# A change to a kernel

A Trainium2 kernel in Tile for eight cores. Each change is traced through the code before it is run; then its result is given, and at the end why.

## The inputs

From the reference program:

~~~python
kernel_name = 'mk_conv_preact_d2_conv_nchw32_a29c12'
~~~

The reference program's inputs, by name, type and shape, before any split over the cores:

~~~text
x: bfloat16 [16, 32, 256, 256]
L0_conv_w_c1: bfloat16 [8, 32]
L0_conv_w_c2: bfloat16 [128, 8]
L0_conv_weight1: bfloat16 [4, 32, 32, 3, 3]
L0_conv_weight2: bfloat16 [4, 32, 32, 3, 3]
L0_conv_weight3: bfloat16 [4, 32, 32, 3, 3]
L1_conv_weight: bfloat16 [32, 32, 64, 64]
L1_conv_bias: bfloat16 [32, 1, 1]
~~~

## The kernel

This version passes the check below.

~~~python
import numpy as np
from concourse import mybir, bass
from concourse.bass import RemoteDMATransfer, Dst
from concourse.libnrt import PhysicalAddress, get_dma_mask_from_physical, logical_to_physical_core_id
from concourse.kernels.custom_comms.mesh import tile_mesh_alltoall_device
BF = mybir.dt.bfloat16
F32 = mybir.dt.float32
ALU = mybir.AluOpType
ACTF = mybir.ActivationFunctionType
AX = mybir.AxisListType
GROUPS = [list(range(8))]
WP = 260
NI = 2
def input_shard_spec():
    return {"x": (("core_a", "core_b", "hbm"), None, None, None)}
def _tables():
    t = {}
    cm = np.arange(128) % 32
    p2 = np.arange(128) % 32
    t["a1"] = np.concatenate(
        [(p2[:, None] // 2 == cm[None, :] // 2) / 8.0, (p2[:, None] == cm[None, :]) / 4.0], 1)
    t["id128"] = np.eye(128)
    t["i4"] = (p2[:, None] == np.arange(32)[None, :]) * 1.0
    t["m4"] = (np.arange(128)[:, None] // 32 == np.arange(4)[None, :]) * 1.0
    k = np.arange(64)
    kh = (k // 8) * 8 + (k % 2) * 4 + (k % 8) // 2 + 96
    kw = np.arange(64) + 96
    h = np.arange(256)
    ah = 2 * np.pi * ((h[:, None] * kh[None, :]) % 256) / 256
    bw = 2 * np.pi * ((h[:, None] * kw[None, :]) % 256) / 256
    f1 = np.concatenate([np.cos(ah), np.sin(ah)], 1)
    t["f1"] = f1.reshape(128, 2, 128).reshape(128, 256)
    f2c = np.concatenate([np.cos(bw), np.sin(bw)], 1)
    f2s = np.concatenate([-np.sin(bw), np.cos(bw)], 1)
    f2 = np.stack([f2c, f2s], 1).reshape(2, 128, 2, 128)
    t["f2"] = f2.transpose(1, 0, 2, 3).reshape(128, 512)
    cb = np.stack([np.cos(bw) + np.sin(bw), np.cos(bw) - np.sin(bw)], 0)
    t["cb"] = cb.transpose(2, 0, 1).reshape(64, 512)
    g = np.stack([np.cos(ah), np.sin(ah)], 0).reshape(2, 128, 2, 64)
    t["gm"] = g.transpose(0, 3, 2, 1).reshape(128, 256)
    return {n: np.ascontiguousarray(a, dtype=np.float32) for n, a in t.items()}
def kernel(tc, ins, outs):
    nc = tc.nc
    x, out = ins["x"], outs[0]
    w5 = ins["L1_conv_weight"]
    V, S, G, T = nc.vector, nc.scalar, nc.gpsimd, nc.tensor
    pid = nc.sync.partition_id()
    with tc.tile_pool(name="dram", bufs=1, space=bass.MemoryType.DRAM) as dp, \
         tc.tile_pool(name="sb", bufs=1) as sp, \
         tc.tile_pool(name="psc", bufs=3, space=bass.MemoryType.PSUM) as psc, \
         tc.tile_pool(name="psl", bufs=2, space=bass.MemoryType.PSUM) as psl:
        def conv_ps():
            return psc.tile([128, 4, 256], F32, name="cps", tag="cps")
        def l1_ps():
            return psl.tile([128, 512], F32, name="lps", tag="lps")
        raws = {}
        def load_chunk(i, q, engines):
            h = q // 2
            if q % 2 == 0:
                raws[i, h] = sp.tile([128, 32, WP], BF, name="raw", tag="big", bufs=4)
            t = raws[i, h]
            v = x[i].rearrange("c (m g) w -> g c m w", g=4)
            o = (q % 2) * 16
            for g in range(4):
                engines[g % len(engines)].dma_start(
                    out=t[32 * g:32 * g + 32, o:o + 16, 2:258], in_=v[g, :, q * 16:q * 16 + 16, :])
        for q in range(4):
            load_chunk(0, q, [nc.sync])
        dum = sp.tile([128, 2], F32, name="dum")
        V.memset(dum[:], 1.0)
        S.activation(dum[:, 1:2], dum[:, 0:1], ACTF.Sqrt)
        tab = {n: nc.inline_tensor(a, name="tab_" + n) for n, a in _tables().items()}
        def const(n, dt, shape):
            t = sp.tile(shape, dt, name="c_" + n)
            G.dma_start(t[:], tab[n][:])
            return t
        a1 = const("a1", F32, [128, 256])
        wc1b = sp.tile([32, 8], BF, name="wc1b")
        G.dma_start(out=wc1b[:], in_=ins["L0_conv_w_c1"].rearrange("k c -> c k"))
        wc2b = sp.tile([8, 4, 32], BF, name="wc2b")
        wc2v = ins["L0_conv_w_c2"].rearrange("(o e) k -> k e o", e=4)
        for e in range(4):
            G.dma_start(out=wc2b[:, e, :], in_=wc2v[:, e, :])
        m4 = const("m4", F32, [128, 4])
        i4 = const("i4", BF, [128, 32])
        wnat = []
        for ci, nm in enumerate(("L0_conv_weight1", "L0_conv_weight2", "L0_conv_weight3")):
            t = sp.tile([128, 288], BF, name=f"wnat{ci}")
            nc.sync.dma_start(out=t[:], in_=ins[nm].rearrange("e o c a b -> (e o) (c a b)"))
            wnat.append(t)
        biasb = sp.tile([128, 1], BF, name="biasb")
        for g in range(4):
            nc.sync.dma_start(out=biasb[32 * g:32 * g + 32, :], in_=ins["L1_conv_bias"].rearrange("o a b -> o (a b)"))
        Z = sp.tile([128, 260], BF, name="Z")
        V.memset(Z[:], 0.0)
        def ring(n, r):
            t = sp.tile([128, r, WP], BF, name=n)
            if n != "xB":
                G.memset(t[:, :, 0:2], 0.0)
                G.memset(t[:, :, 258:260], 0.0)
            return t
        xB, g1, d1, g2, d2 = ring("xB", 8), ring("g1", 12), ring("d1", 12), ring("g2", 8), ring("d2", 12)
        Wc = [sp.tile([128, 3, 3, 2, 32], BF, name=f"Wc{i}") for i in range(NI)]
        for i in range(NI):
            G.memset(Wc[i][:], 0.0)
        f1 = const("f1", BF, [128, 256])
        f2 = const("f2", BF, [128, 512])
        id128 = const("id128", BF, [128, 128])
        cb = const("cb", BF, [64, 512])
        gm = const("gm", BF, [128, 256])
        ND, NA = 20, 4
        bnst = [sp.tile([128, 32, 6], F32, name=f"bnst{i}") for i in range(NI)]
        acc = [sp.tile([128, 2, 4], F32, name=f"acc{i}") for i in range(NI)]
        def stats_dve(i, q, k):
            t, o = raws[i, q // 2], (q % 2) * 16
            V.bn_stats(bnst[i][:, q * 5 + k, :], t[:, o + 2 * k:o + 2 * k + 2, 2:258])
        def stats_act(i, q):
            t, o = raws[i, q // 2], (q % 2) * 16
            src = t[:, o + 10:o + 16, 2:258]
            j1 = sp.tile([128, 6, 256], BF, name="junk", tag="recv1")
            S.activation(j1[:], src, ACTF.Copy, accum_out=acc[i][:, 0, q:q + 1])
            S.activation(j1[:], src, ACTF.Square, accum_out=acc[i][:, 1, q:q + 1])
        gns, cbias = [], []
        def rsqrt(a):
            V.tensor_scalar(a, a, 1e-5, None, ALU.add)
            S.activation(a, a, ACTF.Sqrt)
            S.activation(dum[:, 1:2], dum[:, 0:1], ACTF.Exp)
            V.reciprocal(a, a)
        def weights(i):
            mv = sp.tile([128, 2], F32, name=f"mv{i}")
            V.bn_aggr(mv[:], bnst[i][:, 0:ND, :])
            s2 = sp.tile([128, 2], F32, name=f"s2_{i}")
            sa = sp.tile([128, 2], F32, name=f"sa_{i}")
            V.reduce_sum(sa[:], acc[i][:], axis=AX.X)
            V.tensor_tensor(s2[:, 1:2], mv[:, 0:1], mv[:, 0:1], ALU.mult)
            V.tensor_tensor(s2[:, 1:2], s2[:, 1:2], mv[:, 1:2], ALU.add)
            V.tensor_copy(s2[:, 0:1], mv[:, 0:1])
            V.tensor_scalar(s2[:], s2[:], 40.0 / 64.0, None, ALU.mult)
            V.scalar_tensor_tensor(s2[:], sa[:], 1.0 / 16384.0, s2[:], ALU.mult, ALU.add)
            ps = l1_ps()
            T.matmul(ps[:, 0:2], a1[:, 0:128], s2[:], start=True, stop=True)
            T.matmul(ps[:, 2:3], a1[:, 128:256], s2[:, 0:1], start=True, stop=True)
            gs = sp.tile([128, 3], F32, name=f"gs{i}")
            V.tensor_copy(gs[:], ps[:, 0:3])
            gn = sp.tile([128, 2], F32, name=f"gn{i}")
            gap = sp.tile([128, 1], F32, name=f"gap{i}")
            V.tensor_copy(gn[:, 0:1], gs[:, 0:1])
            V.tensor_tensor(gn[:, 1:2], gs[:, 0:1], gs[:, 0:1], ALU.mult)
            V.tensor_tensor(gn[:, 1:2], gs[:, 1:2], gn[:, 1:2], ALU.subtract)
            rsqrt(gn[:, 1:2])
            V.tensor_scalar(gap[:], gs[:, 2:3], gn[:, 0:1], gn[:, 1:2], ALU.subtract, ALU.mult)
            gns.append(gn)
            ps2 = l1_ps()
            T.matmul(ps2[0:8, 0:1], wc1[:], gap[0:32, :], start=True, stop=True)
            hT = sp.tile([8, 1], F32, name=f"hT{i}")
            V.tensor_scalar(hT[:], ps2[0:8, 0:1], 0.0, None, ALU.max)
            ps3 = l1_ps()
            for g in range(4):
                for e in range(4):
                    T.matmul(ps3[32 * g:32 * g + 32, e:e + 1], wc2[:, e], hT[:], start=True, stop=True)
            mx = sp.tile([128, 1], F32, name=f"mx{i}")
            V.reduce_max(mx[:], ps3[:, 0:4], axis=AX.X)
            lg = sp.tile([128, 4], F32, name=f"lg{i}")
            V.tensor_scalar(lg[:], ps3[:, 0:4], mx[:], None, ALU.subtract)
            ex = sp.tile([128, 4], F32, name=f"ex{i}")
            sm = sp.tile([128, 1], F32, name=f"sm{i}")
            S.activation(ex[:], lg[:], ACTF.Exp, scale=1.0 / 30.0)
            for h in range(2):
                zv = Z[:, 0:64].rearrange("p (j w) -> p j w", w=2)
                V.tensor_scalar(raws[i, h][:, :, 0:2], zv, gn[:, 0:1], None, ALU.add)
                V.tensor_scalar(raws[i, h][:, :, 258:260], zv, gn[:, 0:1], None, ALU.add)
            V.reduce_sum(sm[:], ex[:], axis=AX.X)
            V.reciprocal(sm[:], sm[:])
            V.tensor_tensor(ex[:], ex[:], m4[:], ALU.mult)
            cf = sp.tile([128, 1], F32, name=f"cf{i}")
            V.reduce_sum(cf[:], ex[:], axis=AX.X)
            V.tensor_tensor(cf[:], cf[:], sm[:], ALU.mult)
            D = sp.tile([128, 32], BF, name=f"D{i}")
            V.tensor_scalar(D[:], i4[:], cf[:], None, ALU.mult)
            mb = sp.tile([128, 2], BF, name=f"mb{i}")
            V.tensor_copy(mb[:, 0:1], gn[:, 0:1])
            V.tensor_tensor(mb[:, 1:2], gn[:, 0:1], mb[:, 0:1], ALU.subtract)
            pw = conv_ps()
            for ci in range(3):
                wv = wnat[ci][:].rearrange("p (c k) -> p c k", k=9)
                for r in range(2):
                    for ky in range(3):
                        g = ky + r
                        for kx in range(3):
                            o = (kx * 2 + r) * 32
                            T.matmul(pw[32 * g:32 * g + 32, ci, o:o + 32], wv[:, :, ky * 3 + kx], D[:],
                                     start=True, stop=True)
            pv = pw[:, 0:3, 0:192].rearrange("p i (k r o) -> p i k r o", k=3, r=2)
            for pr, r in ((slice(0, 96), 0), (slice(32, 64), 1), (slice(64, 128), 1)):
                V.tensor_scalar(Wc[i][pr, 0, :, r, :], pv[pr, 0, :, r, :], gn[pr, 1:2], None, ALU.mult)
            for ci in (1, 2):
                for pr, r in ((slice(0, 96), 0), (slice(32, 64), 1), (slice(64, 128), 1)):
                    S.copy(Wc[i][pr, ci, :, r, :], pv[pr, ci, :, r, :])
            pb = l1_ps()
            for half in range(2):
                for dx in range(3):
                    T.matmul(pb[64 * half:64 * half + 64, 0:2], Wc[i][:, 0, dx].rearrange("p r o -> p (r o)"), mb[:],
                             start=(dx == 0), stop=(dx == 2))
            cbi = sp.tile([128, 1], F32, name=f"cbi{i}")
            V.reduce_sum(cbi[:], pb[:, 0:2], axis=AX.X)
            V.tensor_scalar(cbi[:], cbi[:], -1.0, None, ALU.mult)
            cbias.append(cbi)
        for q in range(4):
            for k in range(5):
                stats_dve(0, q, k)
            stats_act(0, q)
        bias = sp.tile([128, 1], F32, name="bias")
        V.tensor_copy(bias[:], biasb[:])
        wc1 = sp.tile([32, 8], F32, name="wc1")
        V.tensor_copy(wc1[:], wc1b[:])
        wc2 = sp.tile([8, 4, 32], F32, name="wc2")
        V.tensor_copy(wc2[:], wc2b[:])
        nbias = sp.tile([128, 1], F32, name="nbias")
        V.tensor_scalar(nbias[:], bias[:], -1.0, None, ALU.mult)
        W2 = sp.tile([128, 4, 64, 64], BF, name="W2")
        G.memset(W2[:], 0.0)
        def build_w2(hf):
            wn = sp.tile([128, 2, 32, 64], BF, name="wn", tag="av")
            for s2 in range(2):
                for s in (2 * hf, 2 * hf + 1):
                    nc.sync.dma_start(out=wn[32 * s2:32 * s2 + 32, s % 2],
                                      in_=w5[:, :, bass.ds(pid * 8 + (4 * s2 + s), 1), :].rearrange("c o x y -> c o (x y)"))
                    if s2 or s:
                        row = 64 - pid * 8 - (4 * s2 + s)
                    else:
                        row = ((8 - pid) % 8) * 8
                    nc.sync.dma_start(out=wn[64 + 32 * s2:96 + 32 * s2, s % 2],
                                      in_=w5[:, :, bass.ds(row, 1), :].rearrange("c o x y -> c o (x y)"))
            for s2 in range(2):
                for s in (2 * hf, 2 * hf + 1):
                    G.tensor_copy(W2[32 * s2:32 * s2 + 32, s, :, 32 * s2:32 * s2 + 32],
                                  wn[32 * s2:32 * s2 + 32, s % 2].rearrange("c o y -> c y o"))
                    pr = slice(64 + 32 * s2, 96 + 32 * s2)
                    sv = wn[pr, s % 2].rearrange("c o y -> c y o")
                    G.tensor_copy(W2[pr, s, 0:1, 32 * s2:32 * s2 + 32], sv[:, 0:1, :])
                    G.tensor_copy(W2[pr, s, 1:64, 32 * s2:32 * s2 + 32], sv[:, 63:0:-1, :])
        def segs(j0, j1, *mods):
            j = j0
            while j < j1:
                n = min([j1 - j] + [m - (j + off) % m for off, m in mods])
                yield j, n
                j += n
        def load_res(i, v):
            xr = sp.tile([128, 8, 256], BF, name="xr", tag="xr", bufs=3)
            vr = x[i][:, 1:253, :].rearrange("c (m g) w -> g c m w", g=4)
            lo, hi = max(8 * v, 1), min(8 * v + 8, 64)
            if hi > lo:
                for g in range(4):
                    nc.sync.dma_start(out=xr[32 * g:32 * g + 32, lo - 8 * v:hi - 8 * v, :],
                                      in_=vr[g, :, lo - 1:hi - 1, :])
            if v == 0:
                nc.sync.dma_start(out=xr[96:128, 0, :], in_=x[i, :, 0, :])
            if v == 8:
                for g in range(3):
                    nc.sync.dma_start(out=xr[32 * g:32 * g + 32, 0, :], in_=x[i, :, 253 + g, :])
            return xr
        def make_xb(i, u):
            lo, hi = max(4 * u, 1), min(4 * u + 4, 65)
            for j, n in segs(lo, hi, (-1, 32)):
                S.copy(xB[0:64, j % 8:j % 8 + n, :], raws[i, (j - 1) // 32][64:128, (j - 1) % 32:(j - 1) % 32 + n, :])
            lo, hi = 4 * u, min(4 * u + 4, 64)
            if hi > lo:
                V.tensor_copy(xB[64:128, lo % 8:lo % 8 + hi - lo, :], raws[i, lo // 32][0:64, lo % 32:lo % 32 + hi - lo, :])
            mean = gns[i][:, 0:1]
            if u == 0:
                V.tensor_scalar(xB[0:64, 0, :], Z[0:64, :], mean[0:64], None, ALU.add)
            if u == 16:
                V.tensor_scalar(xB[64:128, 0, :], Z[64:128, :], mean[64:128], None, ALU.add)
        def mms(i, ci, u, A, B, bmax):
            ps = conv_ps()
            for b in range(2):
                j0 = 4 * u + 2 * b
                if j0 > 64:
                    break
                hi = min(j0 + 2, 65)
                ha, hb = A(max(j0, 1), hi), B(j0, min(hi, bmax + 1))
                for k in range(max(len(ha), len(hb))):
                    for dx in range(3):
                        w = Wc[i][:, ci, dx].rearrange("p r o -> p (r o)")
                        for half, hs in ((0, ha), (1, hb)):
                            if k < len(hs):
                                j, n, t, o = hs[k]
                                T.matmul(ps[64 * half:64 * half + 64, j - 4 * u:j - 4 * u + n, :], w,
                                         t[:, o:o + n, 1 + dx:257 + dx], start=(dx == 0), stop=(dx == 2))
            return ps
        def src_ring(t, r):
            return lambda a, b: [(j, n, t, j % r) for j, n in segs(a, b, (0, r))]
        def src_raw(i):
            return lambda a, b: [(j, n, raws[i, (j - 1) // 32], (j - 1) % 32) for j, n in segs(a, b, (-1, 32))]
        def conv1(i, u):
            ps = mms(i, 0, u, src_raw(i), src_ring(xB, 8), 64)
            cbi = cbias[i]
            def ev(pr, j, n):
                S.activation(g1[pr, j % 12:j % 12 + n, 2:258], ps[pr, j - 4 * u:j - 4 * u + n, :], ACTF.Identity,
                             bias=cbi[pr, :])
            if u == 0:
                ev(slice(0, 128), 1, 3)
                ev(slice(96, 128), 0, 1)
                V.memset(g1[64:96, 0, 2:258], 0.0)
            elif u < 16:
                ev(slice(0, 128), 4 * u, 4)
            else:
                ev(slice(0, 96), 64, 1)
                V.memset(g1[96:128, 64 % 12, 2:258], 0.0)
            if u < 16:
                o = 4 * u % 12
                V.tensor_copy(d1[0:64, o:o + 4, :], g1[64:128, o:o + 4, :])
            for j, n in segs(max(4 * u, 1), min(4 * u + 4, 65), (0, 12), (-1, 12)):
                V.tensor_copy(d1[64:128, (j - 1) % 12:(j - 1) % 12 + n, :], g1[0:64, j % 12:j % 12 + n, :])
        def conv2(i, u):
            ps = mms(i, 1, u, src_ring(g1, 12), src_ring(d1, 12), 63)
            if u == 0:
                S.copy(g2[:, 1:4, 2:258], ps[:, 1:4, :])
                S.copy(g2[64:128, 0, 2:258], ps[64:128, 0, :])
                V.memset(g2[0:64, 0, 2:258], 0.0)
            elif u < 16:
                o = 4 * u % 8
                S.copy(g2[:, o:o + 4, 2:258], ps[:])
            else:
                S.copy(g2[0:64, 0, 2:258], ps[0:64, 0, :])
                V.memset(g2[64:128, 0, 2:258], 0.0)
            for j, n in segs(max(4 * u, 1), min(4 * u + 4, 65), (0, 8), (0, 12)):
                V.tensor_copy(d2[64:128, j % 12:j % 12 + n, :], g2[0:64, j % 8:j % 8 + n, :])
            if u < 16:
                for j, n in segs(4 * u, 4 * u + 4, (0, 8), (1, 12)):
                    V.tensor_copy(d2[0:64, (j + 1) % 12:(j + 1) % 12 + n, :], g2[64:128, j % 8:j % 8 + n, :])
        x1d = [dp.tile([32, 65, 4, 256], BF, name=f"x1d{i}", addr_space="Local") for i in range(NI)]
        st2 = [sp.tile([128, 2, 18], F32, name=f"st2_{i}") for i in range(NI)]
        for i in range(NI):
            G.memset(st2[i][:], 0.0)
        def conv3(i, u, xr):
            ps = mms(i, 2, u, src_ring(d2, 12), src_ring(g2, 8), 64)
            dv = x1d[i][:].rearrange("c j g w -> g c j w")
            o = 4 * (u % 2)
            def add(pr, s, col):
                t = xr[pr, s.start + o:s.stop + o, :]
                V.scalar_tensor_tensor(t, ps[pr, s, :], bias[pr, :], t, ALU.add, ALU.add,
                                       accum_out=st2[i][pr, 0, col:col + 1])
                jk = sp.tile([128, 4, 256], BF, name="jk", tag="jk")
                S.activation(jk[pr, s, :], t, ACTF.Square, bias=nbias[pr, :], accum_out=st2[i][pr, 1, col:col + 1])
            if u == 0:
                add(slice(0, 128), slice(1, 4), 0)
                add(slice(96, 128), slice(0, 1), 17)
            elif u < 16:
                add(slice(0, 128), slice(0, 4), u)
            else:
                add(slice(0, 96), slice(0, 1), 16)
            if u == 1:
                for g in range(4):
                    nc.sync.dma_start(out=dv[g, :, 1:8, :], in_=xr[32 * g:32 * g + 32, 1:8, :])
                nc.sync.dma_start(out=dv[3, :, 0, :], in_=xr[96:128, 0, :])
            elif u == 16:
                for g in range(3):
                    nc.sync.dma_start(out=dv[g, :, 64, :], in_=xr[32 * g:32 * g + 32, 0, :])
            elif u % 2 == 1:
                v = u // 2
                for g in range(4):
                    nc.sync.dma_start(out=dv[g, :, 8 * v:8 * v + 8, :], in_=xr[32 * g:32 * g + 32, :, :])
        x1T = {}
        def load_x1t(i, hc, e):
            if e == 0:
                x1T[i, hc] = sp.tile([128, 16, 2, 256], BF, name="x1T", tag="big", bufs=4)
            src = x1d[i][:].rearrange("c j g w -> c (j g) w")[:, 3:259, :].rearrange("c (p t) w -> p c t w", t=2)
            nc.sync.dma_start(out=x1T[i, hc][16 * e:16 * e + 16], in_=src[16 * e:16 * e + 16, 16 * hc:16 * hc + 16])
        def conv_image(i, hook, piece):
            xrs = {0: load_res(i, 0)}
            make_xb(i, 0)
            for s in range(17 + 3):
                if s < 17:
                    conv1(i, s)
                    if s + 1 < 17:
                        make_xb(i, s + 1)
                piece()
                if 0 <= s - 2 < 17:
                    conv2(i, s - 2)
                piece()
                if 0 <= s - 3 < 17:
                    conv3(i, s - 3, xrs[(s - 3) // 2])
                piece()
                if s % 2 == 0 and s // 2 + 1 <= 8:
                    xrs[s // 2 + 1] = load_res(i, s // 2 + 1)
                done = (s - 4) // 2 if s < 19 else 8
                was = (s - 5) // 2
                if s == 12:
                    for e in range(0, done):
                        load_x1t(i, 0, e)
                elif s > 12:
                    for e in range(was, done):
                        load_x1t(i, 0, e)
                if s == 17:
                    for e in range(0, done):
                        load_x1t(i, 1, e)
                elif s > 17:
                    for e in range(was, done):
                        load_x1t(i, 1, e)
                hook(s)
        r2s = {}
        def gn2(i):
            s2 = sp.tile([128, 2], F32, name=f"s22_{i}")
            V.reduce_sum(s2[:], st2[i][:], axis=AX.X)
            V.tensor_scalar(s2[:], s2[:], 1.0 / 16384.0, None, ALU.mult)
            V.tensor_tensor(s2[:, 0:1], s2[:, 0:1], bias[:], ALU.subtract)
            ps = l1_ps()
            T.matmul(ps[:, 0:2], a1[:, 0:128], s2[:], start=True, stop=True)
            gs = sp.tile([128, 2], F32, name=f"gs2{i}")
            V.tensor_copy(gs[:], ps[:, 0:2])
            r2 = sp.tile([128, 1], F32, name=f"r2{i}")
            V.tensor_tensor(r2[:], gs[:, 0:1], gs[:, 0:1], ALU.mult)
            V.tensor_tensor(r2[:], gs[:, 1:2], r2[:], ALU.subtract)
            rsqrt(r2[:])
            V.tensor_scalar(r2[:], r2[:], 1.0 / 65536.0, None, ALU.mult)
            r2s[i] = r2
        AT, spec, recv1, mixed, recv2, Tp, Vt = ({} for _ in range(7))
        def st1(i, c0):
            if c0 == 0:
                AT[i] = sp.tile([128, 2, 128, 32], BF, name="AT", tag="av")
            xt = x1T[i, c0 // 16]
            ps = l1_ps()
            pv = ps[:].rearrange("p (a c k) -> p a c k", a=2, c=2)
            for wt in range(2):
                for c in range(2):
                    for t in range(2):
                        T.matmul(pv[:, wt, c, :], xt[:, c0 % 16 + c, t, wt * 128:wt * 128 + 128],
                                 f1[:, t * 128:t * 128 + 128], start=(t == 0), stop=(t == 1))
            o = AT[i][:, :, :, c0:c0 + 2]
            iv = pv.rearrange("p a c k -> p a k c")
            if c0 % 4 == 0:
                S.copy(o, iv)
            else:
                V.tensor_copy(o, iv)
        f2v = f2[:].rearrange("p (a b f) -> p a b f", a=2, b=2)
        def st2p(i, q0):
            if q0 == 0:
                spec[i] = sp.tile([128, 8, 256], BF, name="spec", tag="spec")
            ps = l1_ps()
            for q in range(8):
                for e in range(2):
                    n = 0
                    for wt in range(2):
                        for cs in range(2):
                            k0 = cs * 64 + 2 * (q0 + q)
                            T.matmul(ps[64 * e:64 * e + 64, q * 64:q * 64 + 64],
                                     AT[i][:, wt, k0:k0 + 2, :].rearrange("p s c -> p (s c)"),
                                     f2v[:, wt, cs, 64 * e:64 * e + 64], start=(n == 0), stop=(n == 3))
                            n += 1
            o = spec[i][:, q0 // 4:q0 // 4 + 2, :].rearrange("p a f -> p (a f)")
            S.activation(o, ps[:], ACTF.Copy, scale=r2s[i][:])
        def a2a1(i):
            recv1[i] = sp.tile([128, 8, 256], BF, name="recv1", tag="recv1")
            tile_mesh_alltoall_device(tc, recv1[i][:], spec[i][:], replica_groups=GROUPS)
        def mix(i, spl):
            if spl == 0:
                mixed[i] = sp.tile([128, 8, 128], BF, name="mixed", tag="mixed")
            ps = l1_ps()
            pv = ps[:].rearrange("p (k b) -> p k b", k=64)
            for sph in range(2):
                s = spl * 2 + sph
                for kw in range(64):
                    T.matmul(pv[64 * sph:64 * sph + 64, kw, :], W2[:, s, kw, :],
                             recv1[i][:, :, s * 64 + kw], start=True, stop=True)
            V.tensor_copy(mixed[i][:, :, spl * 64:spl * 64 + 64].rearrange("p r f -> p f r"), pv)
        def a2a2(i):
            recv2[i] = sp.tile([128, 8, 128], BF, name="recv2", tag="recv2")
            tile_mesh_alltoall_device(tc, recv2[i][:], mixed[i][:], replica_groups=GROUPS)
        def tpose(i, r0):
            if r0 == 0:
                Tp[i] = sp.tile([64, 64, 32], BF, name="Tp", tag="spec")
            ps = l1_ps()
            for r in range(2):
                for spl in range(2):
                    n = (r * 2 + spl) * 128
                    T.matmul(ps[0:64, n:n + 128], recv2[i][:, r0 + r, spl * 64:spl * 64 + 64], id128[:],
                             start=True, stop=True)
            S.copy(Tp[i][:, r0 * 8:r0 * 8 + 16, :].rearrange("p k o -> p (k o)"), ps[0:64, :])
        def inv_a(i, o0):
            if o0 == 0:
                Vt[i] = sp.tile([128, 32, 256], BF, name="Vt", tag="av")
            ps = l1_ps()
            for o in range(2):
                for v in range(2):
                    T.matmul(ps[64 * v:64 * v + 64, o * 256:o * 256 + 256], Tp[i][:, :, o0 + o],
                             cb[:, v * 256:v * 256 + 256], start=True, stop=True)
            S.copy(Vt[i][:, o0:o0 + 2, :].rearrange("p o w -> p (o w)"), ps[:])
        def inv_b(i, o0, t):
            xt = x1T[i, o0 // 16]
            ps = l1_ps()
            T.matmul(ps[:], gm[:, t * 128:t * 128 + 128],
                     Vt[i][:, o0:o0 + 2, :].rearrange("p o w -> p (o w)"), start=True, stop=True)
            xv = xt[:, o0 % 16:o0 % 16 + 2, t, :]
            V.tensor_tensor(xv, ps[:].rearrange("p (o w) -> p o w", o=2), xv, ALU.add)
        NS = 4
        rbuf = sp.tile([128, NS, 7, 512], BF, name="rbuf")
        oall = out.rearrange("(r i) c (p t) w -> i c p r (t w)", i=NI, t=2)
        oown = out.rearrange("(r i) c (p t) w -> r i p c (t w)", i=NI, t=2)
        def gather(i, c_lo, c_hi):
            def xch(c):
                return x1T[i, c // 16][:, c % 16].rearrange("p t w -> p (t w)")
            with tc.collective(replica_groups=GROUPS, shared_outs=[rbuf[:]], sems=2 * NS, alternate_barrier_sems=True) as cc:
                for arm in tc.SwitchCoreId([mybir.EngineType.Pool], n=128):
                    r = arm.logical % 8
                    phys = [logical_to_physical_core_id(arm.logical - r + s, arm.node_id_4) for s in range(8)]
                    pas = [PhysicalAddress.from_phys(p, node_id=arm.node_id_4) for p in phys]
                    if r == 0:
                        masks = [get_dma_mask_from_physical(arm.pa.phys, p) for p in phys]
                        tot = sum(bin(get_dma_mask_from_physical(p, arm.pa.phys)).count("1") for p in phys[1:])
                        free = 0xffff
                        eng = {}
                        for s in sorted(range(1, 8), key=lambda s: bin(masks[s]).count("1")):
                            e = masks[s] & free
                            eng[s] = e & -e
                            free &= ~eng[s]
                        cc.wait_entry_barrier(synchronizes=[rbuf[:]])
                        def credit(c):
                            k = c % NS
                            sem = cc.sems[NS + k]
                            cc.remote_sem_update(sem, pid=pas[1].pnc, routing_id=pas[1].rid, dma_engine_mask=eng[1],
                                                 release=[rbuf[:, k]])
                            cc.remote_dma_fused([RemoteDMATransfer(
                                dma_engine_mask=eng[s],
                                dst=Dst(rid=pas[s].rid, pnc=pas[s].pnc, write_sem=sem.sem)) for s in range(2, 8)])
                        for c in range(c_lo, c_hi):
                            k = c % NS
                            if c % 4 == 0:
                                nc.gpsimd.dma_start(out=oown[0, i][:, c:c + 4, :],
                                                    in_=x1T[i, c // 16][:, c % 16:c % 16 + 4].rearrange("p c t w -> p c (t w)"))
                            cc.wait_inc(cc.sems[k], tot, acquire=[rbuf[:, k]])
                            nc.gpsimd.dma_start(out=oall[i, c][:, 1:8, :], in_=rbuf[:, k])
                            if c - 1 >= c_lo and c - 1 + NS < c_hi:
                                credit(c - 1)
                    else:
                        mask = get_dma_mask_from_physical(arm.pa.phys, phys[0])
                        for c in range(c_lo, c_hi):
                            k = c % NS
                            if c - NS >= c_lo:
                                cc.wait_inc(cc.sems[NS + k], 1, block_collective=True)
                            cc.remote_dma(rbuf[:, k, r - 1, :], xch(c), remote_sem=cc.sems[k],
                                          pid=pas[0].pnc, routing_id=pas[0].rid, dma_engine_mask=mask)
        weights(0)
        def hook_a(s):
            if s in (0, 2, 4, 6):
                load_chunk(1, s // 2, [nc.sync])
            if s in (1, 8):
                build_w2(s // 8)
            if 3 <= s <= 14:
                q, k = (s - 3) // 3, (s - 3) % 3
                if k < 2:
                    stats_dve(1, q, 2 * k)
                    stats_dve(1, q, 2 * k + 1)
                else:
                    stats_dve(1, q, 4)
                    stats_act(1, q)
            if s == 16:
                weights(1)
        conv_image(0, hook_a, lambda: None)
        slots = [[] for _ in range(60)]
        at = 3
        slots[at].append(lambda: gn2(0))
        for n in range(16):
            slots[at + n // 2].append(lambda n=n: st1(0, 2 * n))
        at += 8
        for n in range(4):
            slots[at + n // 2].append(lambda n=n: st2p(0, 8 * n))
        at += 2
        slots[at].append(lambda: a2a1(0))
        at += 6
        for n in range(2):
            slots[at + n].append(lambda n=n: mix(0, n))
        slots[at + 2].append(lambda: a2a2(0))
        at += 8
        for n in range(4):
            slots[at + n // 2].append(lambda n=n: tpose(0, 2 * n))
        at += 2
        for n in range(16):
            slots[at + n].append(lambda n=n: inv_a(0, 2 * n))
            for t in range(2):
                slots[at + n + 1].append(lambda n=n, t=t: inv_b(0, 2 * n, t))
        slots[at + 17].append(lambda: gather(0, 0, 24))
        assert at + 17 < 60
        turn = iter(slots)
        def piece_b():
            for f in next(turn):
                f()
        conv_image(1, lambda s: None, piece_b)
        gn2(1)
        for n in range(16):
            st1(1, 2 * n)
        for n in range(4):
            st2p(1, 8 * n)
        a2a1(1)
        gather(0, 24, 28)
        mix(1, 0)
        mix(1, 1)
        a2a2(1)
        gather(0, 28, 32)
        for n in range(4):
            tpose(1, 2 * n)
        for n in range(17):
            if n < 16:
                inv_a(1, 2 * n)
            if n:
                inv_b(1, 2 * n - 2, 0)
                inv_b(1, 2 * n - 2, 1)
        gather(1, 0, 32)
~~~

## The check

Each version is built for the chip and then run in the instruction-level simulator with its race detector on. The run must end, and the outputs must be finite and agree with the reference within bounds. A version can fail by a data race, a semaphore race, a deadlock, NaN or inf, wrong values, a read of memory that it has not written, or a refusal by the build. The simulator fills memory that was never written with NaN and refuses most reads of bytes that still belong to an earlier tile. Tile gives a tile its slot at its first write; tiles of one tag take their slots in the order in which the code first writes them, while other ready work may be reordered; a deadlock over slots is found when the kernel is built.

## Change 1, to the kernel above

~~~diff
--- before.py
+++ after.py
@@ -140,6 +140,7 @@
             ps = l1_ps()
             T.matmul(ps[:, 0:2], a1[:, 0:128], s2[:], start=True, stop=True)
             T.matmul(ps[:, 2:3], a1[:, 128:256], s2[:, 0:1], start=True, stop=True)
+            yield
             gs = sp.tile([128, 3], F32, name=f"gs{i}")
             V.tensor_copy(gs[:], ps[:, 0:3])
             gn = sp.tile([128, 2], F32, name=f"gn{i}")
@@ -152,12 +153,14 @@
             gns.append(gn)
             ps2 = l1_ps()
             T.matmul(ps2[0:8, 0:1], wc1[:], gap[0:32, :], start=True, stop=True)
+            yield
             hT = sp.tile([8, 1], F32, name=f"hT{i}")
             V.tensor_scalar(hT[:], ps2[0:8, 0:1], 0.0, None, ALU.max)
             ps3 = l1_ps()
             for g in range(4):
                 for e in range(4):
                     T.matmul(ps3[32 * g:32 * g + 32, e:e + 1], wc2[:, e], hT[:], start=True, stop=True)
+            yield
             mx = sp.tile([128, 1], F32, name=f"mx{i}")
             V.reduce_max(mx[:], ps3[:, 0:4], axis=AX.X)
             lg = sp.tile([128, 4], F32, name=f"lg{i}")
@@ -180,6 +183,7 @@
             mb = sp.tile([128, 2], BF, name=f"mb{i}")
             V.tensor_copy(mb[:, 0:1], gn[:, 0:1])
             V.tensor_tensor(mb[:, 1:2], gn[:, 0:1], mb[:, 0:1], ALU.subtract)
+            yield
             pw = conv_ps()
             for ci in range(3):
                 wv = wnat[ci][:].rearrange("p (c k) -> p c k", k=9)
@@ -196,19 +200,22 @@
             for ci in (1, 2):
                 for pr, r in ((slice(0, 96), 0), (slice(32, 64), 1), (slice(64, 128), 1)):
                     S.copy(Wc[i][pr, ci, :, r, :], pv[pr, ci, :, r, :])
+            yield
             pb = l1_ps()
             for half in range(2):
                 for dx in range(3):
                     T.matmul(pb[64 * half:64 * half + 64, 0:2], Wc[i][:, 0, dx].rearrange("p r o -> p (r o)"), mb[:],
                              start=(dx == 0), stop=(dx == 2))
+            yield
             cbi = sp.tile([128, 1], F32, name=f"cbi{i}")
             V.reduce_sum(cbi[:], pb[:, 0:2], axis=AX.X)
             V.tensor_scalar(cbi[:], cbi[:], -1.0, None, ALU.mult)
             cbias.append(cbi)
-        for q in range(4):
-            for k in range(5):
-                stats_dve(0, q, k)
-            stats_act(0, q)
+        def first_stats():
+            for q in range(4):
+                for k in range(5):
+                    stats_dve(0, q, k)
+                stats_act(0, q)
         bias = sp.tile([128, 1], F32, name="bias")
         V.tensor_copy(bias[:], biasb[:])
         wc1 = sp.tile([32, 8], F32, name="wc1")
@@ -367,38 +374,35 @@
                 x1T[i, hc] = sp.tile([128, 16, 2, 256], BF, name="x1T", tag="big", bufs=4)
             src = x1d[i][:].rearrange("c j g w -> c (j g) w")[:, 3:259, :].rearrange("c (p t) w -> p c t w", t=2)
             nc.sync.dma_start(out=x1T[i, hc][16 * e:16 * e + 16], in_=src[16 * e:16 * e + 16, 16 * hc:16 * hc + 16])
-        def conv_image(i, hook, piece):
-            xrs = {0: load_res(i, 0)}
-            make_xb(i, 0)
-            for s in range(17 + 3):
-                if s < 17:
-                    conv1(i, s)
-                    if s + 1 < 17:
-                        make_xb(i, s + 1)
-                piece()
-                if 0 <= s - 2 < 17:
-                    conv2(i, s - 2)
-                piece()
-                if 0 <= s - 3 < 17:
-                    conv3(i, s - 3, xrs[(s - 3) // 2])
-                piece()
-                if s % 2 == 0 and s // 2 + 1 <= 8:
-                    xrs[s // 2 + 1] = load_res(i, s // 2 + 1)
-                done = (s - 4) // 2 if s < 19 else 8
-                was = (s - 5) // 2
-                if s == 12:
-                    for e in range(0, done):
-                        load_x1t(i, 0, e)
-                elif s > 12:
-                    for e in range(was, done):
-                        load_x1t(i, 0, e)
-                if s == 17:
-                    for e in range(0, done):
-                        load_x1t(i, 1, e)
-                elif s > 17:
-                    for e in range(was, done):
-                        load_x1t(i, 1, e)
-                hook(s)
+        xrs = {}
+        def conv_all(hook, piece):
+            for t in range(17 + 17 + 3):
+                for i in range(NI):
+                    s = t - 17 * i
+                    if not 0 <= s < 20:
+                        continue
+                    if s == 0:
+                        make_xb(i, 0)
+                    if s < 17:
+                        conv1(i, s)
+                        if s + 1 < 17:
+                            make_xb(i, s + 1)
+                        piece()
+                    if 0 <= s - 2 < 17:
+                        conv2(i, s - 2)
+                        piece()
+                    if 0 <= s - 3 < 17:
+                        conv3(i, s - 3, xrs[i, (s - 3) // 2])
+                        piece()
+                    if s % 2 == 1 and s // 2 <= 8:
+                        xrs[i, s // 2] = load_res(i, s // 2)
+                    done = (s - 4) // 2 if s < 19 else 8
+                    was = (s - 5) // 2
+                    for hc, first in ((0, 12), (1, 17)):
+                        if s >= first:
+                            for e in range(0 if s == first else was, done):
+                                load_x1t(i, hc, e)
+                hook(t)
         r2s = {}
         def gn2(i):
             s2 = sp.tile([128, 2], F32, name=f"s22_{i}")
@@ -407,6 +411,7 @@
             V.tensor_tensor(s2[:, 0:1], s2[:, 0:1], bias[:], ALU.subtract)
             ps = l1_ps()
             T.matmul(ps[:, 0:2], a1[:, 0:128], s2[:], start=True, stop=True)
+            yield
             gs = sp.tile([128, 2], F32, name=f"gs2{i}")
             V.tensor_copy(gs[:], ps[:, 0:2])
             r2 = sp.tile([128, 1], F32, name=f"r2{i}")
@@ -540,69 +545,81 @@
                                 cc.wait_inc(cc.sems[NS + k], 1, block_collective=True)
                             cc.remote_dma(rbuf[:, k, r - 1, :], xch(c), remote_sem=cc.sems[k],
                                           pid=pas[0].pnc, routing_id=pas[0].rid, dma_engine_mask=mask)
-        weights(0)
-        def hook_a(s):
-            if s in (0, 2, 4, 6):
-                load_chunk(1, s // 2, [nc.sync])
-            if s in (1, 8):
-                build_w2(s // 8)
-            if 3 <= s <= 14:
-                q, k = (s - 3) // 3, (s - 3) % 3
-                if k < 2:
-                    stats_dve(1, q, 2 * k)
-                    stats_dve(1, q, 2 * k + 1)
-                else:
-                    stats_dve(1, q, 4)
-                    stats_act(1, q)
-            if s == 16:
-                weights(1)
-        conv_image(0, hook_a, lambda: None)
-        slots = [[] for _ in range(60)]
-        at = 3
-        slots[at].append(lambda: gn2(0))
-        for n in range(16):
-            slots[at + n // 2].append(lambda n=n: st1(0, 2 * n))
-        at += 8
-        for n in range(4):
-            slots[at + n // 2].append(lambda n=n: st2p(0, 8 * n))
-        at += 2
-        slots[at].append(lambda: a2a1(0))
-        at += 6
-        for n in range(2):
-            slots[at + n].append(lambda n=n: mix(0, n))
-        slots[at + 2].append(lambda: a2a2(0))
-        at += 8
-        for n in range(4):
-            slots[at + n // 2].append(lambda n=n: tpose(0, 2 * n))
-        at += 2
-        for n in range(16):
-            slots[at + n].append(lambda n=n: inv_a(0, 2 * n))
-            for t in range(2):
-                slots[at + n + 1].append(lambda n=n, t=t: inv_b(0, 2 * n, t))
-        slots[at + 17].append(lambda: gather(0, 0, 24))
-        assert at + 17 < 60
-        turn = iter(slots)
-        def piece_b():
-            for f in next(turn):
-                f()
-        conv_image(1, lambda s: None, piece_b)
-        gn2(1)
-        for n in range(16):
-            st1(1, 2 * n)
-        for n in range(4):
-            st2p(1, 8 * n)
-        a2a1(1)
-        gather(0, 24, 28)
-        mix(1, 0)
-        mix(1, 1)
-        a2a2(1)
-        gather(0, 28, 32)
-        for n in range(4):
-            tpose(1, 2 * n)
-        for n in range(17):
-            if n < 16:
-                inv_a(1, 2 * n)
-            if n:
-                inv_b(1, 2 * n - 2, 0)
-                inv_b(1, 2 * n - 2, 1)
-        gather(1, 0, 32)
+        def schedule():
+            first_stats()
+            for _ in weights(0):
+                pass
+            slots = [[] for _ in range(111)]
+            def put(k, f):
+                slots[k].append(f)
+            w1 = weights(1)
+            for n in range(7):
+                put(34 + 2 * n, lambda: next(w1, None))
+            g2n = gn2(0)
+            at = 63
+            put(at - 2, lambda: next(g2n, None))
+            put(at, lambda: next(g2n, None))
+            for n in range(16):
+                put(at + n // 4, lambda n=n: st1(0, 2 * n))
+            at += 4
+            for n in range(4):
+                put(at + n // 2, lambda n=n: st2p(0, 8 * n))
+            at += 2
+            put(at, lambda: a2a1(0))
+            at += 4
+            for n in range(2):
+                put(at + n, lambda n=n: mix(0, n))
+            put(at + 1, lambda: a2a2(0))
+            at += 6
+            for n in range(4):
+                put(at + n // 2, lambda n=n: tpose(0, 2 * n))
+            at += 2
+            for n in range(17):
+                if n < 16:
+                    put(at + n // 2, lambda n=n: inv_a(0, 2 * n))
+                if n:
+                    for t in range(2):
+                        put(at + n // 2, lambda n=n, t=t: inv_b(0, 2 * n - 2, t))
+            put(at + 9, lambda: gather(0, 0, 26))
+            turn = iter(slots)
+            def piece():
+                for f in next(turn):
+                    f()
+            def hook(t):
+                if t in (0, 2, 4, 6):
+                    load_chunk(1, t // 2, [nc.sync])
+                if t in (1, 8):
+                    build_w2(t // 8)
+                if 3 <= t <= 10:
+                    q, k = (t - 3) // 2, (t - 3) % 2
+                    for n in ((0, 1, 2) if k == 0 else (3, 4)):
+                        stats_dve(1, q, n)
+                    if k:
+                        stats_act(1, q)
+            conv_all(hook, piece)
+            g2n = gn2(1)
+            next(g2n, None)
+            for n in range(16):
+                st1(1, 2 * n)
+                if n == 2:
+                    next(g2n, None)
+            for n in range(4):
+                st2p(1, 8 * n)
+            a2a1(1)
+            gather(0, 26, 29)
+            mix(1, 0)
+            mix(1, 1)
+            a2a2(1)
+            gather(0, 29, 32)
+            for n in range(4):
+                tpose(1, 2 * n)
+            for n in range(17):
+                if n < 16:
+                    inv_a(1, 2 * n)
+                if n:
+                    inv_b(1, 2 * n - 2, 0)
+                    inv_b(1, 2 * n - 2, 1)
+            gather(1, 0, 32)
+        ET = mybir.EngineType
+        with tc.manual_schedule(engines={ET.PE, ET.DVE, ET.Activation, ET.SP}):
+            schedule()
~~~

### Trace

1. The diff, in order.
   - `weights` gains six `yield`s. It touches tags `lps` and `cps`, `Wc`, `gns` and `cbias`.
   - The first statistics move into `first_stats`.
   - `conv_image` becomes `conv_all`, which starts image 1 at t = 17. It touches rings xB/g1/d1/g2/d2, `xr` (now loaded at odd s), `x1T` and `x1d`.
   - `gn2` gains one `yield`, so an `lps` tile is held across it.
   - The schedule moves to 111 slots and the statistics of image 1 to t = 3..10. `gather` ranges become 0-26, 26-29, 29-32.
   - All of it sits in `tc.manual_schedule` for PE, DVE, Activation and SP. Pool is left out.

2. Does every slot run? Each image calls `piece()` 17 times after each of conv1, conv2 and conv3, so 51 per image and 102 in all, against 111 slots. Therefore `next(turn)` never runs out. The highest slot filled follows at = 63, 67, 69, 73, 79, 81. The inverse ends at 81+8 = 89 and gather is at 90. Slots 102..110 are empty, so no work is dropped.

3. Piece numbers against t. t=0:0, t=1:1, t=2:2-3, t=3:4-6, then three per t, so t=13 holds 34-36 and t=16 holds 43-45. At t=17 image 0 gives 46 and 47, then image 1's conv1 gives 48. t=18:49-51, t=19:52-54, t=22:61-63, t=31:88-90.

4. Is `weights(1)` finished before use? Six yields need seven `next` calls, which come at 34, 36, ..., 46. The second appends `gns`, the third writes the raw pads and the seventh appends `cbias`. Image 1's `make_xb(1, 0)` comes after piece 47, so `gns[1]`, the pads, `Wc[1]` and `cbias[1]` all exist. Its statistics: for q, t=3+2q takes k=0,1,2 and t=4+2q takes k=3,4 plus the ACT part. The last is t=10, before piece 34 at t=13. Chunk q is loaded in the hook of t=2q, which precedes 3+2q. All 20 `bnst` rows and both `acc` rows are written.

5. The rings at the overlap. In t=17 image 0 goes first: conv2(0,15) reads rows 60..63, i.e. 0..3 of g1 and d1, then conv1(1,0) writes rows 0..3. Does that hurt conv2(0,16) at t=18? It runs j=64 only: A reads g1 row 64%12 = 4, and B is empty because `min(hi, bmax + 1)` = 64. Row 4 is first rewritten by conv1(1,1), later in t=18. xB is last read by conv1(0,16) at t=16, before `make_xb(1, 0)`.

6. g2 and d2. At t=18 conv2(0,16) writes g2 row 0 and d2[64:128] row 4. Then conv3(0,15) reads d2 rows 0..3 and g2 rows 4..7. At t=19 conv3(0,16) reads d2 row 4 and g2 row 0, and only afterwards does conv2(1,0) write g2 rows 0..3 and d2 rows 1..4. Code order is the right data order, and Tile tracks these RAW and WAR pairs.

7. `xr`, three slots. Tile v is loaded at s=2v+1 and read at s=2v+3 and 2v+4. First trip: v=0 at s=1, used at s=3. Last: v=8 at s=17, used at s=19. Across images, (1,0) at t=18 takes the slot of (0,6), stored at t=16; (1,1) at t=20 takes that of (0,7), stored at t=18. Each store sits earlier on SP than the load that needs its slot, so in-order SP does not lock itself.

8. `big`, four slots: raw(0,0), raw(0,1), raw(1,0), raw(1,1), then x1T. x1T(0,0) at t=12: raw(0,0) is last read by u=8. x1T(0,1) at t=17: raw(0,1) is last read at t=16. x1T(1,0) at t=29: raw(1,0) is done at t=25. x1T(1,1) at t=34: raw(1,1) is done at t=33. All earlier in order.

9. Are the x1T pieces read from written DRAM? Piece e needs j up to 8e+8, so group v=e+1, stored at s=2e+6. At s=12 `done` is 4, so e=3 needs s=12, and its store was issued in the same trip. At s=19 e=7 needs u=16, also stored just before. The hc=1 range is 0..5 at s=17, then 6 at s=18 and 7 at s=19: complete.

10. Image 0's chain. `gn2(0)` starts at slot 61 (t=22), after conv3(0,16) at t=19, and ends at 63. st1 fills 63..66, st2p 67..68, a2a1 is at 69. mix is at 73 and 74, with a2a2 behind mix in 74. tpose is at 79..80 and the inverse at 81..89, where `inv_a(0, 2n)` always precedes `inv_b` of the same columns. The lambdas bind `g2n` late, but it is reassigned only after `conv_all`, so they see `gn2(0)`.

11. `lps`, two slots, with engines now in code order. `weights` holds one tile across each yield, and pieces 34..46 contain no other `lps` user; neither does 62 for `gn2(0)`. After the convolution, `gn2(1)` holds one tile while three `st1` tiles pass. Could the second or third wait for the held slot, whose reader is issued later on DVE? With strict rotation, yes. The allocator takes slots from a free pool, however, so st1's tiles can reuse the other slot, each being freed by its own `S.copy` or `V.tensor_copy`, already earlier in order. That closes it, on the allocator's behaviour.

12. Other single-slot tags. `av`: wn, wn, AT(0), Vt(0), AT(1), Vt(1), with AT(1) written after slot 89. `spec`: spec(0), Tp(0), spec(1), Tp(1) in order. `recv1`: junk tiles end at t=10, before a2a1. build_w2(1) at t=8 makes SP wait for Pool copies of the first wn; those need only DMAs already issued on SP and the W2 memset. No cycle.

13. The gather ranges. Core 0's own rows are copied at c=0,4,...,24 in the first call and c=28 in the second, covering 0..31; all `inv_b` precede slot 90, so c=24's block of four is complete. Credits in the first call go to c'=0..21, and senders wait for c=4..25: 22 and 22, with matching k. Calls of three never reach `c - NS >= c_lo`, and issue no credit. An untouched `cc.sems[k]` is neither waited on nor incremented there. Collectives keep their old order, identical on all cores.

14. PSUM and SBUF totals: no tile is added; PSUM is 3×2 + 2×1 = 8 banks, the chip's count.

15. Weighing. No read precedes its writer and no order inversion was found. The riskiest new access is the held `ps` of `gn2(1)`, closed by free-pool slots and `if n == 2: next(g2n, None)`. Residual risk lies in fixed order meeting Pool's free schedule, a possible deadlock. The forecast is that the version passes.

Verdict before the run: it passes the check (chance of passing: 81 in 100).

### Result

The version passed the check.

## Why change 1 passed

A near version deadlocked:

~~~text
concourse.bass_interp.DeadlockException: Deadlock detected!
Tile xr_1547 (needed by I-1548, InstDMACopy from kernel.py::261) is waiting for a slot of tag 'xr' (without tag= or offset=, a tile's tag is its name) of pool 'sb' (bufs=3); all of that tag's slots are held by xr_1118, xr_1279, xr_1518.
If the tiles on a line above must be live at the same time, raise bufs= for their tag or give some of them another tag.
Core 0, ins I-1549, InstDMACopy from kernel.py::261 deadlocked waiting for instruction I-1548, InstDMACopy from kernel.py::261 to start in instruction I-1549
[cut]
~~~

From that version to this one:

~~~diff
--- before.py
+++ after.py
@@ -383,5 +383,4 @@
                         continue
                     if s == 0:
-                        xrs[i, 0] = load_res(i, 0)
                         make_xb(i, 0)
                     if s < 17:
@@ -396,6 +395,6 @@
                         conv3(i, s - 3, xrs[i, (s - 3) // 2])
                         piece()
-                    if s % 2 == 0 and s // 2 + 1 <= 8:
-                        xrs[i, s // 2 + 1] = load_res(i, s // 2 + 1)
+                    if s % 2 == 1 and s // 2 <= 8:
+                        xrs[i, s // 2] = load_res(i, s // 2)
                     done = (s - 4) // 2 if s < 19 else 8
                     was = (s - 5) // 2
~~~

The place most likely to break is tag `xr`, with `bufs=3`, where image 1 overlaps image 0 at t = 17 to 19. `manual_schedule` includes SP, so SP's DMAs presumably follow code order. A load that needs a slot must then follow the store that frees it.

Here tile v is loaded by `if s % 2 == 1 and s // 2 <= 8:` at s = 2v+1 and stored at s = 2v+4 (v = 8 at s = 19). At t = 17 only (0,7) and (0,8) are live. At t = 18 image 0 stores (0,7), then (1,0) is loaded. At t = 19 (0,8) is stored, and at t = 20 (1,1) loads.

The near version loaded v = 0 at s = 0 and tile s // 2 + 1 at every even s up to 14. At t = 17 it therefore loaded both (1,0) and (1,1) while (0,7) and (0,8) were live. Four tiles needed three slots, and the store freeing (0,7) came later on SP, at t = 18. The message lists three holders of `xr`; by this count they are (0,7), (0,8) and (1,0), with (1,1) waiting.

In the kernel before the change image 1's loads followed all of image 0's stores in code order. The deciding rule comes from the code and the message: a slot frees only after its last reader, and a fixed queue cannot pass a blocked load.

On a chip. No chip run of this version is shown, and a pass in the simulator leaves that open.

The trace in hindsight. Step 7 decided it; its numbers recount correctly.

Step 4 is false in "the third writes the raw pads": three yields precede that code, so the fourth call writes them, at slot 40, still before image 1's convolution.

Step 11 is false in "`weights` holds one tile across each yield": none is held across the fourth (`ps3` already read) or fifth (`pb` not yet written), so four of six. Its closing rests on the builder taking `lps` slots from a free pool rather than rotating them. The pass settles that doubt for this order, and with it step 15's worry that Pool's free schedule might deadlock against the fixed queues.

To carry over. When two passes are overlapped under a fixed issue order, count the live tiles of each tag at the overlap, and check that the store freeing a slot comes earlier on its queue than the load that takes it.
